# A change to a kernel

A Trainium2 kernel in raw Bass. Each change is traced through the code before it is run; then its result is given, and at the end why.

## The inputs

From the reference program:

~~~python
kernel_name = 'mk_perceiver_d1_seqx_r4_c2b384'
~~~

The reference program's inputs, by name, type and shape:

~~~text
x: float32 [32, 32, 256]
ctx_1024: float32 [32, 257, 256]
L0_xattn_Wq: float32 [256, 256]
L0_xattn_bq: float32 [256]
L0_xattn_Wk: float32 [256, 256]
L0_xattn_bk: float32 [256]
L0_xattn_Wv: float32 [256, 256]
L0_xattn_bv: float32 [256]
L0_attn_Wq: float32 [256, 1024]
L0_attn_Wk: float32 [256, 1024]
L0_attn_Wv: float32 [256, 1024]
L0_attn_Wo: float32 [1024, 256]
L0_attn_W_feat: float32 [64, 128]
L0_ffn_w1: float32 [1024, 256]
L0_ffn_w2: float32 [256, 1024]
~~~

## The kernel

This version passes the check below. Parts that the changes do not touch are left out, as marked.

~~~python
from contextlib import ExitStack
import concourse.bass as bass
import numpy as np
from concourse import mybir
F32 = mybir.dt.float32
F32R = mybir.dt.float32r
BF16 = mybir.dt.bfloat16
ALU = mybir.AluOpType
ACT = mybir.ActivationFunctionType
AX = mybir.AxisListType
P = 128
B, T, D = 32, 32, 256
L = 257
NG = B * T // P
BG = P // T
PT = 2 * T
DC = D // P
H, HD, NF = 16, 64, 128
E = H * HD
HALF_E = E // 2
PAIRS = H // 2
STEPS = 2 * PAIRS
HALF = NG // 2
TOK = HALF * P
VW = HD + 1
HID = 4 * D
HC = HID // P
LN_EPS, DEN_EPS, Q_EPS = 1e-5, 1e-6, 1e-5
ROUND = 12582912.0
CB = 3
LAST = NG - 1
def build(nc, x, ctx, ctxT, xWq, bq, xWk, bk, xWvT, bv, aWq, aWk, aWv, aWo, Wf, w1T, w2T,
          ident_d, mask_d, seq_d, out):
    with ExitStack() as stack:
        def sem(name):
            return stack.enter_context(nc.semaphore(name))
        def bank(name, shape, dt=F32):
            return stack.enter_context(nc.psum_tensor(name, shape, dt))
        base = (nc.sbuf_base + 63) // 64 * 64
        size = {F32: 4, F32R: 4, BF16: 2}
        class Region:
            def __init__(self, at):
                self.at = at
            def take(self, name, shape, dt=F32):
                t = nc.alloc_sbuf_tensor_at(name, shape, dt, offset=self.at)
                self.at += (int(np.prod(shape[1:])) * size[dt] + 31) // 32 * 32
                return t
        keep = Region(base)
        res = keep.take("res", [P, NG, D])
        nT_hi = keep.take("nT_hi", [P, DC, NG * P], F32R)
        nT_lo = keep.take("nT_lo", [P, DC, NG * P], F32R)
        wp_raw = keep.take("wp_raw", [P, 2, DC, P])
        w1q = keep.take("w1q", [P, DC, HID], BF16)
        w2q = keep.take("w2q", [P, HC, D], BF16)
        ident = keep.take("ident", [P, P])
        identb = keep.take("identb", [P, P], BF16)
        mask = keep.take("mask", [P, PT])
        feat = keep.take("feat", [P, NF])
        feat_hi = keep.take("feat_hi", [P, NF], F32R)
# ... lines 60 to 71 left out
        qsc = keep.take("qsc", [P, 8, NG])
        den = keep.take("den", [P, 2, 2 * HALF])
        rden = keep.take("rden", [P, 2, 2 * HALF])
        bqk = keep.take("bqk", [P, 4, DC])
        spare = keep.take("spare", [P, 2])
        v_aug = Region(keep.at)
        keep_v = v_aug
        va = keep_v.take("va", [P, NG, H, VW])
        z = Region(keep_v.at)
        phi = [[[z.take(f"phi{h}{t}{hd}", [P, TOK]) for hd in range(2)] for t in range(2)] for h in range(2)]
        wv_hi = keep_v.take("wv_hi", [P, DC, E], F32R)
        wv_lo = keep_v.take("wv_lo", [P, DC, E], F32R)
        ctx_at = keep_v.at
        z = Region(ctx_at)
        cT = [z.take(f"cT{i}", [P, DC, BG, L]) for i in range(CB)]
        cn = [z.take(f"cn{i}", [P, BG, 2, D]) for i in range(CB)]
        end_ctx = z.at
        z = Region(ctx_at)
        y = z.take("y", [P, NG, E])
        wo = z.take("wo", [P, HC, D])
        wo_hi = z.take("wo_hi", [P, HC, D], F32R)
        work_at = max(end_ctx, z.at)
        z2 = Region(work_at)
        x_hi = [[z2.take(f"x_hi{h}{t}", [P, TOK], F32R) for t in range(2)] for h in range(2)]
        x_lo = [[z2.take(f"x_lo{h}{t}", [P, TOK], F32R) for t in range(2)] for h in range(2)]
        sq_hi = [[z2.take(f"sq_hi{h}{t}", [P, TOK], F32R) for t in range(2)] for h in range(2)]
        sq_lo = [[z2.take(f"sq_lo{h}{t}", [P, TOK], F32R) for t in range(2)] for h in range(2)]
        sq = [[z2.take(f"sq{h}{t}", [P, TOK]) for t in range(2)] for h in range(2)]
        w1_raw = z2.take("w1_raw", [P, DC, HID])
        w2_raw = z2.take("w2_raw", [P, HC, D])
        smk = [z2.take(f"smk{h}", [P, 2 * HALF, PT]) for h in range(2)]
        z = Region(work_at)
        wv_raw = z.take("wv_raw", [P, DC, E])
        xwq = z.take("xwq", [P, DC, D])
        xwk = z.take("xwk", [P, DC, D])
        xwv = z.take("xwv", [P, DC, D])
        bvb = z.take("bvb", [P, D])
        m_hi = z.take("m_hi", [P, DC, D], F32R)
        m_lo = z.take("m_lo", [P, DC, D], F32R)
        v1b = z.take("v1b", [P, D + 2])
        xn = z.take("xn", [P, HALF, D])
        xT_hi = z.take("xT_hi", [P, DC, TOK], F32R)
        xT_lo = z.take("xT_lo", [P, DC, TOK], F32R)
        qkT = [z.take(f"qkT{i}", [P, DC, TOK]) for i in range(2)]
        prob = [z.take(f"prob{i}", [P, L + 3]) for i in range(2)]
        pT = z.take("pT", [P, 2, P])
        cl = z.take("cl", [P, NG, D])
        z.at = max(z.at, z2.at - 2 * size[F32] * 2 * HALF * PT)
        xn2 = [z.take(f"xn2_{i}", [P, D]) for i in range(2)]
        z.at = max(z.at, z2.at)
        xwv_hi = z.take("xwv_hi", [P, DC, D], F32R)
        xwv_lo = z.take("xwv_lo", [P, DC, D], F32R)
        av = z.take("av", [P, D])
        avT_hi = z.take("avT_hi", [P, DC, P], F32R)
        avT_lo = z.take("avT_lo", [P, DC, P], F32R)
        wo_lo = Region(z2.at).take("wo_lo", [P, HC, D], F32R)
        z3 = Region(work_at)
        yT_hi = [z3.take(f"yT_hi{i}", [P, HC, P], F32R) for i in range(2)]
        yT_lo = [z3.take(f"yT_lo{i}", [P, HC, P], F32R) for i in range(2)]
        xn3 = z3.take("xn3", [P, D])
        xr3 = z3.take("xr3", [P, D])
        aq = z3.take("aq", [P, D], BF16)
        aqT = z3.take("aqT", [P, DC, P], BF16)
        hid = [z3.take(f"hid{i}", [P, HID]) for i in range(2)]
        hr = z3.take("hr", [P, HID])
        hq = z3.take("hq", [P, HID], BF16)
        hqT = z3.take("hqT", [P, HC, P], BF16)
        hr_last = z3.take("hr_last", [P, HID])
        hqT_last = z3.take("hqT_last", [P, HC, P], BF16)
        fin = [z3.take(f"fin{i}", [P, D]) for i in range(2)]
        top = max(z.at, z2.at, z3.at)
        assert top <= nc.sbuf_usable_end, (top, nc.sbuf_usable_end)
        b0, b1, b2, b3 = (bank(f"b{i}", [P, 512]) for i in range(4))
        b45 = bank("b45", [P, 2, 512])
        b67 = bank("b67", [P, 2, 512])
        b4, b5, b6, b7 = b45[:, 0, :], b45[:, 1, :], b67[:, 0, :], b67[:, 1, :]
        def load_last(eng, b, g0, g1):
            eng.dma_start(cl[T * b:T * (b + 1), g0:g1, :], ctx[:, 2 * P, :].rearrange(
                "(g b) d -> b g d", b=BG)[b:b + 1, g0:g1].broadcast_to([T, g1 - g0, D])
                ).then_inc(ld_cl[(g0 + 1) // 2], 16)
        def qk_bank(j, m):
            return (b7, b6)[m][:, 0:D] if j < 2 else b7[:, m * D:(m + 1) * D]
        def out_bank(g):
            return b2[:, 0:D] if g == LAST - 1 else b7[:, 0:D]
        def proj_bank(s, t):
            return ((b5, b7), (b4, b6))[s][t] if s < 2 else (b0, b1)[t][:]
        ld_x = [sem(f"ld_x{i}") for i in range(3)]
        ld_cl = [sem(f"ld_cl{i}") for i in range(3)]
        ld_m, ld_bq, ld_bk, ld_ident, ld_bv = (sem(n) for n in ("ld_m", "ld_bq", "ld_bk", "ld_ident", "ld_bv"))
        ld_c, ld_wv, ld_xwv, ld_w1, ld_w2, ld_qk, ld_wo = (
            sem(n) for n in ("ld_consts", "ld_wv", "ld_xwv", "ld_w1", "ld_w2",
                             "ld_qk", "ld_wo"))
        ld_cT = [sem(f"ld_cT{i}") for i in range(CB)]
# ... lines 165 to 171 left out
        wv_h, wv_l = sem("wv_h"), sem("wv_l")
        split1, w_sum, w_bc, w_scale, w_half, w_low, w_quant = (
            sem(n) for n in ("split1", "w_sum", "w_bc", "w_scale", "w_half", "w_low", "w_quant"))
        ln_var = [sem(f"ln_var{i}") for i in range(3)]
        ln_rstd = [sem(f"ln_rstd{i}") for i in range(3)]
        ln_out = [sem(f"ln_out{i}") for i in range(3)]
        t_sum = sem("t_sum")
        xT_mm, xT_h, xT_l = sem("xT_mm"), sem("xT_h"), sem("xT_l")
        qk_mm, qk_cp = sem("qk_mm"), sem("qk_cp")
        sc_mm, sc_bias, sc_exp = sem("sc_mm"), sem("sc_bias"), sem("sc_exp")
        pT_mm, pT_cp = sem("pT_mm"), sem("pT_cp")
        av_mm, av_cp, avT_mm, avT_h, avT_l = (sem(n) for n in ("av_mm", "av_cp", "avT_mm", "avT_h", "avT_l"))
        wv_mm, x1_cp = sem("wv_mm"), sem("x1_cp")
        nT_mm, nT_h, nT_l = sem("nT_mm"), sem("nT_h"), sem("nT_l")
        v_mm, v_cp = sem("v_mm"), sem("v_cp")
        w_split, wo_split = sem("w_split"), sem("wo_split")
        a_mm = sem("a_mm")
        x_h, x_l = sem("x_h"), sem("x_l")
        sq_f, sq_h, sq_l = sem("sq_f"), sem("sq_h"), sem("sq_l")
        f_mm, f_exp = sem("f_mm"), sem("f_exp")
        s_mm, s_mask = sem("s_mm"), sem("s_mask")
        n_mm, n_den, n_rden, n_y = (sem(n) for n in ("n_mm", "n_den", "n_rden", "n_y"))
        out_scale = [sem(f"out_scale{i}") for i in range(2)]
        yT_mm, yT_a, yT_d, o_mm, x2_cp = (sem(n) for n in ("yT_mm", "yT_a", "yT_d", "o_mm", "x2_cp"))
        a_scale, ar_r, aq_r, aqT_mm, aqT_cp = (sem(n) for n in ("a_scale", "ar_r", "aq_r", "aqT_mm", "aqT_cp"))
        h_mm, h_act, h_scale, hr_r, hq_r, hqT_mm, hqT_cp, f2_mm, fin_r = (
            sem(n) for n in ("h_mm", "h_act", "h_scale", "hr_r", "hq_r", "hqT_mm", "hqT_cp", "f2_mm", "fin_r"))
        hr_d, hT_mm, hT_a, hT_d = (sem(n) for n in ("hr_d", "hT_mm", "hT_a", "hT_d"))
        block = stack.enter_context(nc.Block())
        @block.sync
        def _(sp):
            def load_cT(g):
                if g >= CB:
                    sp.wait_ge(sc_mm, g - CB + 1)
                sp.dma_start(cT[g % CB][:], ctxT[:, BG * g:BG * (g + 1), :].rearrange(
                    "(c p) b k -> p c b k", p=P)).then_inc(ld_cT[g % CB], 16)
            def load_cn(g):
                if g >= CB:
                    sp.wait_ge(av_mm, g - CB + 1)
                sp.dma_start(cn[g % CB][:], ctx[BG * g:BG * (g + 1), 0:2 * P, :].rearrange(
                    "b (p c) d -> p b c d", c=2)).then_inc(ld_cn[g % CB], 16)
            def load_pair(p):
                for t, w in enumerate((aWq, aWk)):
                    sp.dma_start(wp_raw[:, t], w.rearrange("(c p) n -> p c n", p=P)[:, :, p * P:(p + 1) * P]
                                 ).then_inc(ld_qk, 16)
            def load_x(n, g0, g1):
                sp.dma_start(res[:, g0:g1, :], x.rearrange("(g p) d -> p g d", p=P)[:, g0:g1, :]).then_inc(ld_x[n], 16)
            load_x(0, 0, 2)
            sp.dma_start(xwk[:], xWk.rearrange("(c p) d -> p c d", p=P)).then_inc(ld_m, 16)
            load_x(1, 2, 4)
            load_cT(0)
            load_cn(0)
            sp.dma_start(cT[1][:], ctxT[:, BG:2 * BG, :].rearrange("(c p) b k -> p c b k", p=P)).then_inc(ld_cT[1], 16)
            load_x(2, 4, NG)
            sp.dma_start(cn[1][:], ctx[BG:2 * BG, 0:2 * P, :].rearrange("b (p c) d -> p b c d", c=2)
                         ).then_inc(ld_cn[1], 16)
            sp.dma_start(cT[2][:], ctxT[:, 2 * BG:3 * BG, :].rearrange("(c p) b k -> p c b k", p=P)
                         ).then_inc(ld_cT[2], 16)
            sp.dma_start(cn[2][:], ctx[2 * BG:3 * BG, 0:2 * P, :].rearrange("b (p c) d -> p b c d", c=2)
                         ).then_inc(ld_cn[2], 16)
            for b in range(BG):
                load_last(sp, b, 2, 4)
            load_cT(3)
            sp.dma_start(wv_raw[:], aWv.rearrange("(c p) n -> p c n", p=P)).then_inc(ld_wv, 16)
            load_cn(3)
            load_cT(4)
            for b in range(BG):
                load_last(sp, b, 4, NG)
            load_cn(4)
            for g in range(5, NG):
                if g == NG - 2:
                    load_pair(0)
                    sp.dma_start(mask[:], mask_d).then_inc(ld_c, 16)
                    sp.dma_start(feat[0:HD, :], Wf).then_inc(ld_c, 16)
                    sp.dma_start(feat[HD:P, :], Wf).then_inc(ld_c, 16)
                load_cT(g)
                load_cn(g)
            sp.wait_ge(av_cp, NG)
            sp.dma_start(w1_raw[:], w1T.rearrange("(c p) n -> p c n", p=P)).then_inc(ld_w1, 16)
            sp.dma_start(w2_raw[:], w2T.rearrange("(c p) n -> p c n", p=P)).then_inc(ld_w2, 16)
            sp.dma_start(wo[:], aWo.rearrange("(c p) n -> p c n", p=P)).then_inc(ld_wo, 16)
            for p in range(1, PAIRS):
                sp.wait_ge(w_split, p * 4)
                load_pair(p)
            outv = out.rearrange("(g p) d -> g p d", p=P)
            for g in range(NG):
                sp.wait_ge(fin_r, g + 1)
                sp.dma_start(outv[g], fin[g % 2][:]).then_inc(stored[g % 2], 16)
            for s in stored:
                sp.wait_ge(s, 16 * NG // 2)
        @block.gpsimd
        def _(pool):
            nc.gpsimd.memset(ones[:], 1.0).then_inc(setup_pool, 1)
            nc.gpsimd.memset(va[:, :, :, HD:VW], 1.0).then_inc(setup_pool, 1)
            def x_rstd(j):
                pool.wait_ge(ln_var[0], j + 1)
                nc.gpsimd.tensor_tensor(lnr[:, 0, 2 * j:2 * j + 2], lnv[:, 0, 2 * j:2 * j + 2],
                                        mh[:, 0:2], ALU.pow).then_inc(ln_rstd[0], 1)
            def add_bias(g):
                pool.wait_ge(ln_out[0], g + 1)
                if g == 0:
                    pool.wait_ge(ld_bv, 16)
                nc.gpsimd.tensor_tensor(res[:, g, :], res[:, g, :], bvb[:], ALU.add).then_inc(res_b, 1)
            def rstd(n, g):
                pool.wait_ge(ln_var[n], g + 1)
                nc.gpsimd.tensor_tensor(lnr[:, n, g:g + 1], lnv[:, n, g:g + 1], mh[:, 0:1],
                                        ALU.pow).then_inc(ln_rstd[n], 1)
            pool.wait_ge(setup_dve, 1)
            x_rstd(0)
            x_rstd(1)
            pool.wait_ge(ln_out[0], 4)
            pool.wait_ge(ld_xwv, 16)
            nc.gpsimd.tensor_copy(xwv_hi[:], xwv[:]).then_inc(split1, 1)
            pool.wait_ge(split1, 1)
            for c in range(DC):
                nc.gpsimd.tensor_tensor(xwv_lo[:, c], xwv[:, c], xwv_hi[:, c].bitcast(F32),
# ... lines 288 to 291 left out
            def split_pair(p, waits):
                pool.wait_ge(ld_qk, p * 32 + 32)
                for t in range(2):
                    if waits is not None:
                        pool.wait_ge(a_mm, waits + t)
                    nc.gpsimd.tensor_copy(wp_hi[:, t], wp_raw[:, t]).then_inc(w_split, 1)
                    pool.wait_ge(w_split, p * 4 + 2 * t + 1)
                    nc.gpsimd.tensor_tensor(wp_lo[:, t], wp_raw[:, t], wp_hi[:, t].bitcast(F32),
                                            ALU.subtract).then_inc(w_split, 1)
            for g in range(NG):
# ... lines 302 to 304 left out
                if g < 4:
                    pool.wait_ge(ln_out[1], g + 1)
                if g == 0:
                    add_bias(3)
# ... lines 309 to 313 left out
            def squares_low(s):
                for t in range(2):
                    pool.wait_ge(sq_f, 2 * s + t + 1)
                    pool.wait_ge(sq_h, 2 * s + t + 1)
                    if s >= 2:
                        pool.wait_ge(f_mm, 4 * (s - 2) + 2 * t + 2)
                    nc.gpsimd.tensor_tensor(sq_lo[s % 2][t][:], sq[s % 2][t][:], sq_hi[s % 2][t][:].bitcast(F32),
                                            ALU.subtract).then_inc(sq_l, 1)
            def quantise_w(k):
                n, at = k // 4, slice(512 * (k % 4), 512 * (k % 4 + 1))
                raw = (w1_raw, w2_raw)[n][:].rearrange("p c n -> p (c n)")[:, at]
                dst = (w1q, w2q)[n][:].rearrange("p c n -> p (c n)")[:, at]
                if k == 0:
                    pool.wait_ge(w_half, 2)
                nc.gpsimd.tensor_scalar(dst, raw, wsum[:, 6 + n:7 + n], None, ALU.is_lt).then_inc(w_low, 1)
                pool.wait_ge(w_low, 2 * k + 1)
                nc.gpsimd.tensor_scalar(raw, raw, wsum[:, 4 + n:5 + n], None, ALU.is_gt).then_inc(w_low, 1)
                pool.wait_ge(w_low, 2 * k + 2)
                nc.gpsimd.tensor_tensor(dst, raw, dst, ALU.subtract).then_inc(w_quant, 1)
            def split_wo(k):
                if k == 0:
                    pool.wait_ge(ld_wo, 16)
                at = slice(2 * k, 2 * k + 2)
                nc.gpsimd.tensor_copy(wo_hi[:, at], wo[:, at]).then_inc(wo_split, 1)
                pool.wait_ge(wo_split, 2 * k + 1)
                nc.gpsimd.tensor_tensor(wo_lo[:, at], wo[:, at], wo_hi[:, at].bitcast(F32),
                                        ALU.subtract).then_inc(wo_split, 1)
            for s in range(STEPS):
                if s % 2 == 1 and s // 2 + 1 < PAIRS:
                    split_pair(s // 2 + 1, 2 * s + 1)
                squares_low(s)
                if s in (2, 4, 6, 8):
                    split_wo(s // 2 - 1)
                if s % 2 == 0 and s >= 4:
                    quantise_w(s // 2 - 2)
            quantise_w(6)
            quantise_w(7)
            def round_a(g):
                pool.wait_ge(a_scale, g + 1)
                if g >= 1:
                    pool.wait_ge(aq_r, g)
                nc.gpsimd.tensor_scalar(xr3[:], xn3[:], qsc[:, 2, g:g + 1], ROUND, ALU.mult, ALU.add).then_inc(ar_r, 1)
            def round_h(g):
                pool.wait_ge(h_scale, g + 1)
                if g >= 1:
                    pool.wait_ge(hq_r, g)
                nc.gpsimd.tensor_scalar(hr[:], hid[g % 2][:], qsc[:, 6, g:g + 1], ROUND, ALU.mult,
                                        ALU.add).then_inc(hr_r, 1)
            def output_scale(k, n, g, ready):
                pool.wait_ge(ready, g + 1)
                nc.gpsimd.tensor_tensor(qsc[:, k + 3, g:g + 1], qsc[:, k + 1, g:g + 1], wsum[:, 2 + n:3 + n],
                                        ALU.mult).then_inc(out_scale[n], 1)
            for i in range(NG + 1):
                if i < NG:
# ... lines 368 to 376 left out
        def _(act):
            def copy(dst, src):
                return nc.scalar.activation(dst, src, ACT.Copy)
            def xT(j):
                act.wait_ge(xT_mm, j + 1)
                if j >= 2:
                    act.wait_ge(qk_mm, 2 * j - 2)
                copy(xT_hi[:, :, (j % 2) * 2 * P:(j % 2 + 1) * 2 * P], b5.rearrange("p (c n) -> p c n", c=DC)
                     ).then_inc(xT_h, 1)
            def qk(j):
                at = (j % 2) * 2 * P
                for m in range(DC):
                    act.wait_ge(qk_mm, 2 * j + m + 1 if j < 2 else 2 * j + 2)
                    if j == 0 and m == 0:
                        act.wait_ge(u_cp, 1)
                    nc.scalar.activation(qkT[j // 2][:, m, at:at + 2 * P], qk_bank(j, m), ACT.Identity,
                                         bias=bqk[:, 2, m:m + 1]).then_inc(qk_cp, 1)
            def exp(g):
                act.wait_ge(sc_bias, g + 1)
                if g >= 2:
                    act.wait_ge(pT_mm, g - 1)
                    act.wait_ge(av_cp, g - 1)
                nc.scalar.activation(prob[g % 2][:, 0:L], b1[:, 0:L], ACT.Exp, bias=sm[:, 2, g:g + 1],
                                     accum_out=sm[:, 3, g:g + 1]).then_inc(sc_exp, 1)
            def pTc(g):
                act.wait_ge(pT_mm, g + 1)
                if g >= 1:
                    act.wait_ge(av_mm, g)
                copy(pT[:], b3[:, 0:2 * P]).then_inc(pT_cp, 1)
            def avT(g):
                act.wait_ge(avT_mm, g + 1)
                if g >= 1:
                    act.wait_ge(wv_mm, g)
                copy(avT_hi[:], b4[:, D:2 * D]).then_inc(avT_h, 1)
            def nT(g):
                act.wait_ge(nT_mm, g + 1)
                copy(nT_hi[:, :, g * P:(g + 1) * P], b3[:, D:2 * D]).then_inc(nT_h, 1)
            def vcopy(g, hh):
                act.wait_ge(v_mm, 2 * g + hh + 1)
                if g == 0:
                    act.wait_ge(setup_pool, 2)
                copy(va[:, g, hh * 8:hh * 8 + 8, 0:HD], (b2[:], b6)[hh].rearrange("p (h d) -> p h d", d=HD)
                     ).then_inc(v_cp, 1)
            def weight_sum(n, raw, junk_out, load):
                act.wait_ge(load, 16)
                nc.scalar.activation(junk_out, raw, ACT.Abs, accum_out=wsum[:, n:n + 1]).then_inc(w_sum, 1)
            def squares(s, *ts):
                for t in ts or (0, 1):
                    act.wait_ge(a_mm, s * 2 + 1 + t)
                    if s >= 2:
                        act.wait_ge(sq_l, 2 * (s - 2) + t + 1)
                        act.wait_ge(f_mm, 4 * (s - 2) + 2 * t + 2)
                    nc.scalar.activation(sq[s % 2][t][:], proj_bank(s, t), ACT.Square).then_inc(sq_f, 1)
                    nc.scalar.activation(sq_hi[s % 2][t][:], proj_bank(s, t), ACT.Square).then_inc(sq_h, 1)
            def split_wv(hh):
                if hh == 0:
                    act.wait_ge(ld_wv, 16)
                cols = slice(HALF_E * hh, HALF_E * (hh + 1))
                copy(wv_hi[:, :, cols], wv_raw[:, :, cols]).then_inc(wv_h, 1)
# ... lines 436 to 440 left out
            for b in range(BG):
                load_last(act, b, 0, 2)
            act.dma_start(bvb[:], bv.rearrange("(a d) -> a d", a=1).broadcast_to([P, D])).then_inc(ld_bv, 16)
            act.wait_ge(m_mm, 1)
            copy(m_hi[:], b4.rearrange("p (c d) -> p c d", c=DC)).then_inc(m_h, 1)
# ... lines 446 to 475 left out
            def features(s, *ts):
                if s >= 2:
                    act.wait_ge(s_mm, s - 1)
                for t in ts or (0, 1):
                    for a in range(2):
                        act.wait_ge(f_mm, 4 * s + 2 * t + a + 1)
                        nc.scalar.activation(phi[s % 2][t][a][:], (b2, b3)[a][:], ACT.Exp).then_inc(f_exp, 1)
            for i in range(1, STEPS + 1):
                if i == 1:
                    features(0, 0)
                if i < STEPS:
                    squares(i)
                if i == 1:
# ... lines 489 to 491 left out
                if i == 1:
                    weight_sum(0, w1_raw[:], w1q[:], ld_w1)
                if i == 2:
                    weight_sum(1, w2_raw[:], w2q[:], ld_w2)
            def yTc(g, c):
                if g >= 2:
                    act.wait_ge(o_mm, g - 1)
                act.wait_ge(yT_mm, 2 * g + c + 1)
                copy(yT_hi[g % 2][:, 4 * c:4 * c + 4, :], (b0, b1)[c][:]).then_inc(yT_a, 1)
            def cast_a(g):
                act.wait_ge(ar_r, g + 1)
                if g >= 1:
                    act.wait_ge(aqT_mm, g)
                nc.scalar.activation(aq[:], xr3[:], ACT.Copy, bias=-ROUND).then_inc(aq_r, 1)
            def aqTc(g):
                act.wait_ge(aqT_mm, g + 1)
                if g >= 1:
                    act.wait_ge(h_mm, 2 * g)
                copy(aqT[:], b3[:].bitcast(BF16)[:, 0:D]).then_inc(aqT_cp, 1)
            def gelu(g):
                if g >= 2:
                    act.wait_ge(hr_r, g - 1)
                act.wait_ge(out_scale[0], g + 1)
                for c in range(2):
                    act.wait_ge(h_mm, 2 * g + c + 1)
                    nc.scalar.activation(hid[g % 2][:, 512 * c:512 * c + 512], b45[:, c, :], ACT.Gelu,
                                         scale=qsc[:, 3, g:g + 1]).then_inc(h_act, 1)
            def cast_h(g):
                act.wait_ge(hr_r, g + 1)
                if g >= 1:
                    act.wait_ge(hqT_mm, g)
                nc.scalar.activation(hq[:], hr[:], ACT.Copy, bias=-ROUND).then_inc(hq_r, 1)
            def hqTc(g):
                act.wait_ge(hqT_mm, g + 1)
                if g >= 1:
                    act.wait_ge(f2_mm, g)
                copy(hqT[:], b6.bitcast(BF16)).then_inc(hqT_cp, 1)
            def late_hqTc(g, c):
                act.wait_ge(hT_mm, 2 * (g - LAST + 1) + c + 1)
                if g < LAST:
                    act.wait_ge(f2_mm, g)
                nc.scalar.activation((hqT, hqT_last)[g - LAST + 1][:, 4 * c:4 * c + 4, :],
                                     (b0[:], b1[:], b4)[2 * (g - LAST + 1) + c], ACT.Copy, bias=-ROUND
                                     ).then_inc(hT_a, 1)
            nc.scalar.activation(spare[:], ones[:, 0:2], ACT.Gelu)
            yTc(0, 0)
            yTc(0, 1)
            act.wait_ge(s_mask, STEPS)
            for i in range(NG + 1):
                if i + 1 < NG:
                    yTc(i + 1, 0)
                if 0 <= i - 1 < LAST:
                    cast_a(i - 1)
                    aqTc(i - 1)
                if 0 <= i - 3 < LAST - 1:
                    hqTc(i - 3)
                if i + 1 < NG:
                    yTc(i + 1, 1)
                if 0 <= i - 1 < NG:
                    gelu(i - 1)
                if 0 <= i - 2 < LAST - 1:
                    cast_h(i - 2)
            late_hqTc(LAST - 1, 0)
            late_hqTc(LAST - 1, 1)
            late_hqTc(LAST, 0)
        @block.vector
        def _(dve):
            count = [0]
            def link(ins):
                count[0] += 1
                ins.then_inc(dve_step, 1)
                dve.wait_ge(dve_step, count[0])
            def mark(ins):
                count[0] += 1
                ins.then_inc(dve_step, 1)
            def settle():
                dve.wait_ge(dve_step, count[0])
# ... lines 569 to 577 left out
            def normalise(dst, n, g):
                dve.wait_ge(ln_rstd[n], g // 2 + 1 if n == 0 else g + 1)
                return nc.vector.tensor_scalar(dst, res[:, g, :], lnm[:, n, g, 0:1], lnr[:, n, g:g + 1],
                                               ALU.subtract, ALU.mult)
            def x_norm(g):
                if g >= HALF:
                    dve.wait_ge(xT_mm, (g - HALF) // 2 + 1)
                    dve.wait_ge(t_sum, g - HALF + 1)
                normalise(xn[:, g % HALF, :], 0, g).then_inc(ln_out[0], 1)
            def xT(j):
                dve.wait_ge(xT_h, j + 1)
                if j >= 2:
                    dve.wait_ge(qk_mm, 2 * j - 2)
                at = slice((j % 2) * 2 * P, (j % 2 + 1) * 2 * P)
                nc.vector.tensor_tensor(xT_lo[:, :, at], b5.rearrange("p (c n) -> p c n", c=DC),
                                        xT_hi[:, :, at].bitcast(F32), ALU.subtract).then_inc(xT_l, 1)
            def t_dot(g):
                dve.wait_ge(ln_out[0], g + 1)
                dve.wait_ge(xT_mm, g // 2 + 1)
                nc.vector.tensor_tensor_reduce(xn[:, g % HALF, :], xn[:, g % HALF, :], v1b[:, 0:D], 1.0, 0.0, ALU.mult,
                                               ALU.add, sm[:, 6, g:g + 1]).then_inc(t_sum, 1)
            def t_bias(j):
                t_dot(2 * j)
                t_dot(2 * j + 1)
                dve.wait_ge(t_sum, 2 * j + 2)
                link(nc.vector.tensor_scalar(sm[:, 5, 2 * j:2 * j + 2], sm[:, 6, 2 * j:2 * j + 2],
                                             v1b[:, D:D + 1], None, ALU.add))
# ... lines 605 to 625 left out
            def avT(g):
                dve.wait_ge(avT_h, g + 1)
                if g >= 1:
                    dve.wait_ge(wv_mm, g)
                nc.vector.tensor_tensor(avT_lo[:], b4[:, D:2 * D], avT_hi[:].bitcast(F32),
                                        ALU.subtract).then_inc(avT_l, 1)
            def softmax_bias(g):
                dve.wait_ge(sc_mm, g + 1)
                link(nc.vector.tensor_reduce(sm[:, 0, g:g + 1], b1[:, 0:L], AX.X, ALU.max))
                link(nc.vector.tensor_tensor(sm[:, 1, g:g + 1], sm[:, 0, g:g + 1], sm[:, 5, g:g + 1], ALU.add))
                nc.vector.tensor_tensor(sm[:, 2, g:g + 1], sm[:, 5, g:g + 1], sm[:, 1, g:g + 1],
                                        ALU.subtract).then_inc(sc_bias, 1)
            def avc(g):
                dve.wait_ge(av_mm, g + 1)
                if g >= 1:
                    dve.wait_ge(avT_mm, g)
                if g in (0, 2, 4):
                    dve.wait_ge(ld_cl[g // 2], 16 * BG)
                nc.vector.scalar_tensor_tensor(out=av[:], in0=cl[:, g, :], scalar=prob[g % 2][:, L - 1:L],
                                               in1=b4[:, 0:D], op0=ALU.mult, op1=ALU.add).then_inc(av_cp, 1)
            def x1(g):
                dve.wait_ge(wv_mm, g + 1)
                dve.wait_ge(res_b, g + 1)
                nc.vector.scalar_tensor_tensor(out=res[:, g, :], in0=b0[:, 0:D], scalar=sm[:, 4, g:g + 1],
                                               in1=res[:, g, :], op0=ALU.mult, op1=ALU.add).then_inc(x1_cp, 1)
            def x2_norm(g):
                if g >= 2:
                    dve.wait_ge(nT_mm, g - 1)
                normalise(xn2[g % 2][:], 1, g).then_inc(ln_out[1], 1)
            def nT(g):
                dve.wait_ge(nT_h, g + 1)
                nc.vector.tensor_tensor(nT_lo[:, :, g * P:(g + 1) * P], b3[:, D:2 * D].rearrange("p (c n) -> p c n", c=DC),
                                        nT_hi[:, :, g * P:(g + 1) * P].bitcast(F32), ALU.subtract).then_inc(nT_l, 1)
            def inverse_sum(g):
                dve.wait_ge(sc_exp, g + 1)
                mark(nc.vector.reciprocal(sm[:, 4, g:g + 1], sm[:, 3, g:g + 1]))
            def weight_scales():
                dve.wait_ge(w_bc, 1)
                nc.vector.tensor_scalar(wsum[:, 2:4], b5[:, 508:510], 1.0 / (D * HID), Q_EPS, ALU.mult,
                                        ALU.max).then_inc(w_scale, 1)
                dve.wait_ge(w_scale, 1)
                for at, half in ((4, 0.5), (6, -0.5)):
                    nc.vector.tensor_scalar(wsum[:, at:at + 2], wsum[:, 2:4], half, None, ALU.mult).then_inc(w_half, 1)
            def copies(s, *ts):
                for t in ts or (0, 1):
                    dve.wait_ge(sq_h, 2 * s + t + 1)
                    if s >= 2:
                        dve.wait_ge(f_mm, 4 * (s - 2) + 2 * t + 2)
                    nc.vector.tensor_copy(x_hi[s % 2][t][:], proj_bank(s, t)).then_inc(x_h, 1)
                    dve.wait_ge(x_h, 2 * s + t + 1)
                    nc.vector.tensor_tensor(x_lo[s % 2][t][:], proj_bank(s, t), x_hi[s % 2][t][:].bitcast(F32),
                                            ALU.subtract).then_inc(x_l, 1)
            def split_features():
                link(nc.vector.tensor_copy(feat_hi[:], feat[:]))
                mark(nc.vector.tensor_tensor(feat_lo[:], feat[:], feat_hi[:].bitcast(F32), ALU.subtract))
            def split_wv_low(hh, c):
                dve.wait_ge(wv_h, hh + 1)
                cols = slice(HALF_E * hh, HALF_E * (hh + 1))
                nc.vector.tensor_tensor(wv_lo[:, c, cols], wv_raw[:, c, cols], wv_hi[:, c, cols].bitcast(F32),
                                        ALU.subtract).then_inc(wv_l, 1)
# ... lines 686 to 720 left out
                    x_norm(4)
                    x_norm(5)
                if i == 2:
                    split_wv_low(0, 0)
                    split_wv_low(0, 1)
                if i == 3:
                    x_norm(6)
                    x_norm(7)
                if i == 6:
                    nc.vector.tensor_copy(identb[:], ident[:]).then_inc(id_cp, 1)
                    dve.wait_ge(ld_c, 48)
                    split_features()
                if i == NG + 1:
                    copies(0, 1)
            def masked(s):
                dve.wait_ge(s_mm, s + 1)
                if s >= 2:
                    dve.wait_ge(n_mm, s - 1)
                nc.vector.tensor_tensor(
                    smk[s % 2][:], b45[:, s % 2, :].rearrange("p (g n) -> p g n", n=PT),
                    mask[:].rearrange("p (a n) -> p a n", a=1).broadcast_to([P, 2 * HALF, PT]),
                    ALU.mult).then_inc(s_mask, 1)
            def outputs(s):
                h, pair = s % 2, s // 2
                dve.wait_ge(n_mm, s + 1)
                acc = b67[:, :, 0:HALF * VW].rearrange("p a (g n) -> p a g n", n=VW)
                d4 = den[:, h, :].rearrange("p (a g o) -> p a g o", a=2, o=1)
                nc.vector.tensor_scalar(d4, acc[:, :, :, HD:VW], DEN_EPS, None, ALU.add).then_inc(n_den, 1)
                dve.wait_ge(n_den, s + 1)
                nc.vector.reciprocal(rden[:, h, :], den[:, h, :]).then_inc(n_rden, 1)
                dve.wait_ge(n_rden, s + 1)
                for a in range(2):
                    nc.vector.tensor_tensor(
                        y[:, HALF * h:HALF * (h + 1), pair * P + a * HD:pair * P + (a + 1) * HD], acc[:, a, :, 0:HD],
                        rden[:, h, HALF * a:HALF * (a + 1)].rearrange("p (g o) -> p g o", o=1).broadcast_to([P, HALF, HD]),
                        ALU.mult).then_inc(n_y, 1)
            for i in range(1, STEPS):
                copies(i)
                if i == 4:
                    weight_scales()
                if i >= 2:
                    masked(i - 2)
                if i >= 3:
                    outputs(i - 3)
            def yTc(g, c):
                if g >= 2:
                    dve.wait_ge(o_mm, g - 1)
                dve.wait_ge(yT_a, 2 * g + c + 1)
                nc.vector.tensor_tensor(yT_lo[g % 2][:, 4 * c:4 * c + 4, :].rearrange("p c n -> p (c n)"),
                                        (b0, b1)[c][:], yT_hi[g % 2][:, 4 * c:4 * c + 4, :].bitcast(F32).rearrange(
                                            "p c n -> p (c n)"), ALU.subtract).then_inc(yT_d, 1)
            masked(STEPS - 2)
            outputs(STEPS - 3)
            outputs(STEPS - 2)
            masked(STEPS - 1)
            yTc(0, 0)
            yTc(0, 1)
            outputs(STEPS - 1)
            def x2(g):
                dve.wait_ge(o_mm, g + 1)
                nc.vector.tensor_tensor(res[:, g, :], b2[:, 0:D], res[:, g, :], ALU.add).then_inc(x2_cp, 1)
                dve.wait_ge(x2_cp, g + 1)
                stats(2, g, g + 1)
            def scales(k, g, ready):
                link(nc.vector.tensor_scalar(qsc[:, k + 1, g:g + 1], qsc[:, k, g:g + 1], Q_EPS, 1.0 / 127.0,
                                             ALU.max, ALU.mult))
                nc.vector.reciprocal(qsc[:, k + 2, g:g + 1], qsc[:, k + 1, g:g + 1]).then_inc(ready, 1)
            def quant_a(g):
# ... lines 789 to 791 left out
                dve.wait_ge(ln_out[2], g + 1)
                link(nc.vector.tensor_reduce(qsc[:, 0, g:g + 1], xn3[:], AX.X, ALU.max, apply_absolute_value=True))
                scales(0, g, a_scale)
                if g == LAST:
                    dve.wait_ge(a_scale, g + 1)
                    dve.wait_ge(aq_r, g)
                    nc.vector.tensor_scalar(xr3[:], xn3[:], qsc[:, 2, g:g + 1], ROUND, ALU.mult,
                                            ALU.add).then_inc(ar_r, 1)
            def late_aqTc(g):
                dve.wait_ge(aqT_mm, g + 1)
                dve.wait_ge(h_mm, 2 * g)
                nc.vector.tensor_scalar(aqT[:], b3[:, 0:D].rearrange("p (c n) -> p c n", n=P), -ROUND, None,
                                        ALU.add).then_inc(aqT_cp, 1)
            def quant_h(g):
                dve.wait_ge(h_act, 2 * g + 2)
                link(nc.vector.tensor_reduce(qsc[:, 4, g:g + 1], hid[g % 2][:], AX.X, ALU.max,
                                             apply_absolute_value=True))
                scales(4, g, h_scale)
                if g == LAST:
                    dve.wait_ge(h_scale, g + 1)
                    for c in range(2):
                        at = slice(512 * c, 512 * c + 512)
                        nc.vector.tensor_scalar(hr_last[:, at], hid[g % 2][:, at], qsc[:, 6, g:g + 1], ROUND, ALU.mult,
                                                ALU.add).then_inc(hr_d, 1)
            def late_hqTc():
                dve.wait_ge(hT_mm, 4)
                nc.vector.tensor_scalar(hqT_last[:, HC // 2:HC, :], b5.rearrange("p (c n) -> p c n", n=P), -ROUND, None,
                                        ALU.add).then_inc(hT_d, 1)
            def final(g):
                dve.wait_ge(f2_mm, g + 1)
                dve.wait_ge(out_scale[1], g + 1)
                if g >= 2:
                    dve.wait_ge(stored[g % 2], 16 * (g // 2))
                nc.vector.scalar_tensor_tensor(out=fin[g % 2][:], in0=out_bank(g), scalar=qsc[:, 7, g:g + 1],
                                               in1=res[:, g, :], op0=ALU.mult, op1=ALU.add).then_inc(fin_r, 1)
            for i in range(NG):
                if i < 3:
# ... lines 829 to 849 left out
        def _(pe):
            def three(acc, l_hi, l_lo, r_hi, r_lo, first, last):
                pe.matmul(acc, l_hi, r_lo, start=first, stop=False)
                pe.matmul(acc, l_lo, r_hi, start=False, stop=False)
                return pe.matmul(acc, l_hi, r_hi, start=False, stop=last)
            def warm(n):
                for _ in range(n):
                    pe.matmul(b2[:, D:D + P], ones[:], ones[:], start=True, stop=True)
# ... lines 858 to 865 left out
            def bias_u():
                pe.wait_ge(ld_bq, 16)
                for m in range(DC):
                    for c in range(DC):
                        mm = pe.matmul(b2[:, 2 * m:2 * m + 2], xwk[:, c, m * P:(m + 1) * P],
                                       bqk[:, 0, c:c + 1].broadcast_to([P, 2]), start=(c == 0), stop=(c == DC - 1))
                mm.then_inc(u_mm, 1)
# ... lines 873 to 917 left out
            def pTt(g):
                pe.wait_ge(sc_exp, g + 1)
                if g >= 1:
                    pe.wait_ge(pT_cp, g)
                if g >= 2:
                    pe.wait_ge(nT_l, g - 1)
                for c in range(2):
                    mm = pe.transpose(b3[:, c * P:(c + 1) * P], prob[g % 2][:, c:2 * P:2], ident[:])
                mm.then_inc(pT_mm, 1)
# ... lines 927 to 936 left out
            def avTt(g):
                pe.wait_ge(av_cp, g + 1)
                if g >= 1:
                    pe.wait_ge(avT_l, g)
                for c in range(DC):
                    mm = pe.transpose(b4[:, D + c * P:D + (c + 1) * P], av[:, c * P:(c + 1) * P], ident[:])
                mm.then_inc(avT_mm, 1)
# ... lines 944 to 953 left out
            def nT(g):
                pe.wait_ge(ln_out[1], g + 1)
                pe.wait_ge(pT_cp, min(g + 2, NG))
                if g >= 1:
                    pe.wait_ge(nT_l, g)
                for c in range(DC):
                    mm = pe.transpose(b3[:, D + c * P:D + (c + 1) * P], xn2[g % 2][:, c * P:(c + 1) * P], ident[:])
                mm.then_inc(nT_mm, 1)
            def values(g, hh):
                pe.wait_ge(nT_l, g + 1)
# ... lines 964 to 973 left out
            def project(s, h, ts=(0, 1)):
                for t in ts:
                    if s >= 2 and h == 0:
                        pe.wait_ge(w_split, 2 * s + 2 * t + 2)
                    for c in range(DC):
                        mm = three(proj_bank(s, t), wp_hi[:, t, c, :], wp_lo[:, t, c, :],
                                   nT_hi[:, c, TOK * h:TOK * (h + 1)], nT_lo[:, c, TOK * h:TOK * (h + 1)],
                                   c == 0, c == DC - 1)
                    mm.then_inc(a_mm, 1)
# ... lines 983 to 1024 left out
            def exponents(s, t):
                h = s % 2
                pe.wait_ge(x_l, 2 * s + t + 1)
                pe.wait_ge(sq_l, 2 * s + t + 1)
                terms = ((feat_hi, x_hi[h][t]), (feat_lo, x_hi[h][t]), (feat_hi, x_lo[h][t]),
                         (neg_half, sq_hi[h][t]), (neg_half, sq_lo[h][t]))
                for n, (w, v) in enumerate(terms):
                    for a in range(2):
                        if n == 0 and 4 * s + 2 * t + a >= 2:
                            pe.wait_ge(f_exp, 4 * s + 2 * t + a - 1)
                        rows = slice(HD * a, HD * (a + 1))
                        mm = pe.matmul((b2, b3)[a][:], w[rows, :], v[rows, :], start=(n == 0), stop=(n == 4))
                        if n == 4:
                            mm.then_inc(f_mm, 1)
            def attention(s):
                h = s % 2
                pe.wait_ge(f_exp, 4 * s + 4)
                if s >= 2:
                    pe.wait_ge(s_mask, s - 1)
                for a in range(2):
                    for g in range(HALF):
                        for b in range(P // PT):
                            at = slice(g * P + b * PT, g * P + (b + 1) * PT)
                            mm = pe.matmul(b45[PT * b:PT * (b + 1), h, (a * HALF + g) * PT:(a * HALF + g + 1) * PT],
                                           phi[h][1][a][:, at], phi[h][0][a][:, at], start=True, stop=True)
                mm.then_inc(s_mm, 1)
            def numerators(s):
                h, pair = s % 2, s // 2
                pe.wait_ge(s_mask, s + 1)
                if s >= 1:
                    pe.wait_ge(n_y, 2 * s)
                for g in range(HALF):
                    for b, a in ((0, 0), (1, 1), (0, 1), (1, 0)):
                        keys = slice(PT * b, PT * (b + 1))
                        mm = pe.matmul(b67[keys, a, g * VW:(g + 1) * VW], smk[h][keys, a * HALF + g, :],
                                       va[keys, HALF * h + g, pair * 2 + a, :], start=True, stop=True)
                mm.then_inc(n_mm, 1)
            pe.wait_ge(v_cp, 2 * NG - 1)
            exponents(0, 0)
            pe.wait_ge(v_cp, 2 * NG)
            project(1, 1)
            exponents(0, 1)
            for i in range(2, STEPS):
                if i > 2:
                    pe.wait_ge(x_l, 2 * i)
                    pe.wait_ge(sq_h, 2 * i)
                project(i, i % 2)
                if i == 4:
                    pe.wait_ge(w_sum, 2)
                    pe.wait_ge(s_mask, 2)
                    pe.matmul(b5[:, 508:510], ones[:], wsum[:, 0:2], start=True, stop=True).then_inc(w_bc, 1)
                exponents(i - 1, 0)
                if i == 2:
                    pe.wait_ge(x_l, 4)
                if i == 5:
                    pe.wait_ge(w_scale, 1)
                attention(i - 2)
                if i >= 3:
                    numerators(i - 3)
                exponents(i - 1, 1)
            def yTt(g, c):
                pe.wait_ge(n_y, 4 * PAIRS - 2 if g < HALF else 4 * PAIRS)
                if g >= 1:
                    pe.wait_ge(yT_d, 2 * g - 1 + c)
                for k in range(4):
                    mm = pe.transpose((b0, b1)[c][:, k * P:(k + 1) * P], y[:, g, (4 * c + k) * P:(4 * c + k + 1) * P],
                                      ident[:])
                mm.then_inc(yT_mm, 1)
            exponents(STEPS - 1, 0)
            attention(STEPS - 2)
            numerators(STEPS - 3)
            exponents(STEPS - 1, 1)
            numerators(STEPS - 2)
            attention(STEPS - 1)
            yTt(0, 0)
            yTt(0, 1)
            numerators(STEPS - 1)
            def project_out(g):
                if g == 0:
                    pe.wait_ge(wo_split, 8)
                if g >= 1:
                    pe.wait_ge(x2_cp, g)
                for c in range(HC):
                    if c % 4 == 0:
                        pe.wait_ge(yT_d, 2 * g + 1 + c // 4)
                    mm = three(b2[:, 0:D], yT_hi[g % 2][:, c, :], yT_lo[g % 2][:, c, :], wo_hi[:, c, :],
                               wo_lo[:, c, :], c == 0, c == HC - 1)
                mm.then_inc(o_mm, 1)
            def aqTt(g):
# ... lines 1114 to 1116 left out
                for c in range(DC):
                    at = slice(c * P, (c + 1) * P)
                    if g < LAST:
                        mm = pe.transpose(b3[:].bitcast(BF16)[:, at], aq[:, at], identb[:])
# ... lines 1121 to 1123 left out
            def layer1(g):
                pe.wait_ge(aqT_cp, g + 1)
                if g == 0:
                    pe.wait_ge(w_quant, 4)
                for hh in range(2):
                    if g >= 1:
# ... lines 1130 to 1134 left out
            def hqTt(g):
                pe.wait_ge(hq_r, g + 1)
                if g >= 1:
                    pe.wait_ge(hqT_cp, g)
                for c in range(HC):
                    mm = pe.transpose(b6.bitcast(BF16)[:, c * P:(c + 1) * P], hq[:, c * P:(c + 1) * P], identb[:])
                mm.then_inc(hqT_mm, 1)
# ... lines 1142 to 1153 left out
            def layer2(g):
                if g == 0:
                    pe.wait_ge(w_quant, 8)
                if g < LAST - 1:
                    pe.wait_ge(hqT_cp, g + 1)
# ... lines 1159 to 1172 left out
            def keep_warm(n):
                pe.wait_ge(hqT_cp, LAST - 1)
                for _ in range(n):
                    pe.matmul(b6[:, 0:P], ones[:], ones[:], start=True, stop=True)
# ... lines 1177 to 1200 left out
def kernel(**inputs):
# ... lines 1202 to 1220 left out
    for name, v in data.items():
        v = np.ascontiguousarray(v)
        arrays[f"in_{name}"] = v
        args[name] = nc.dram_tensor(f"in_{name}", v.shape, F32, kind="ExternalInput").ap()
    args["out"] = nc.dram_tensor("out", (B * T, D), F32, kind="ExternalOutput").ap()
# ... lines 1226 to 1229 left out
~~~

## The check

Each version is built for the chip and then run in the instruction-level simulator with its race detector on. The run must end, and the outputs must be finite and agree with the reference within bounds. A version can fail by a data race, a semaphore race, a deadlock, NaN or inf, wrong values, a read of memory that it has not written, or a refusal by the build. The simulator fills memory that was never written with NaN and refuses most reads of bytes that still belong to an earlier tile.

## Change 1, to the kernel above

~~~diff
--- before.py
+++ after.py
@@ -97,9 +97,10 @@
         sq_hi = [[z2.take(f"sq_hi{h}{t}", [P, TOK], F32R) for t in range(2)] for h in range(2)]
         sq_lo = [[z2.take(f"sq_lo{h}{t}", [P, TOK], F32R) for t in range(2)] for h in range(2)]
         sq = [[z2.take(f"sq{h}{t}", [P, TOK]) for t in range(2)] for h in range(2)]
+        w2_raw = z2.take("w2_raw", [P, HC, D])
+        smk = [z2.take(f"smk{h}", [P, 2 * HALF, P // PT, PT]) for h in range(2)]
+        wo_lo = Region(z2.at).take("wo_lo", [P, HC, D], F32R)
         w1_raw = z2.take("w1_raw", [P, DC, HID])
-        w2_raw = z2.take("w2_raw", [P, HC, D])
-        smk = [z2.take(f"smk{h}", [P, 2 * HALF, PT]) for h in range(2)]
         z = Region(work_at)
         wv_raw = z.take("wv_raw", [P, DC, E])
         xwq = z.take("xwq", [P, DC, D])
@@ -116,15 +117,13 @@
         prob = [z.take(f"prob{i}", [P, L + 3]) for i in range(2)]
         pT = z.take("pT", [P, 2, P])
         cl = z.take("cl", [P, NG, D])
-        z.at = max(z.at, z2.at - 2 * size[F32] * 2 * HALF * PT)
+        z.at = max(z.at, z2.at - 2 * size[F32] * 2 * HALF * P - size[F32] * DC * HID)
         xn2 = [z.take(f"xn2_{i}", [P, D]) for i in range(2)]
-        z.at = max(z.at, z2.at)
         xwv_hi = z.take("xwv_hi", [P, DC, D], F32R)
         xwv_lo = z.take("xwv_lo", [P, DC, D], F32R)
         av = z.take("av", [P, D])
         avT_hi = z.take("avT_hi", [P, DC, P], F32R)
         avT_lo = z.take("avT_lo", [P, DC, P], F32R)
-        wo_lo = Region(z2.at).take("wo_lo", [P, HC, D], F32R)
         z3 = Region(work_at)
         yT_hi = [z3.take(f"yT_hi{i}", [P, HC, P], F32R) for i in range(2)]
         yT_lo = [z3.take(f"yT_lo{i}", [P, HC, P], F32R) for i in range(2)]
@@ -189,7 +188,7 @@
         x_h, x_l = sem("x_h"), sem("x_l")
         sq_f, sq_h, sq_l = sem("sq_f"), sem("sq_h"), sem("sq_l")
         f_mm, f_exp = sem("f_mm"), sem("f_exp")
-        s_mm, s_mask = sem("s_mm"), sem("s_mask")
+        s_mm, s_mask, s_zero = sem("s_mm"), sem("s_mask"), sem("s_zero")
         n_mm, n_den, n_rden, n_y = (sem(n) for n in ("n_mm", "n_den", "n_rden", "n_y"))
         out_scale = [sem(f"out_scale{i}") for i in range(2)]
         yT_mm, yT_a, yT_d, o_mm, x2_cp = (sem(n) for n in ("yT_mm", "yT_a", "yT_d", "o_mm", "x2_cp"))
@@ -247,9 +246,10 @@
                 load_cT(g)
                 load_cn(g)
             sp.wait_ge(av_cp, NG)
-            sp.dma_start(w1_raw[:], w1T.rearrange("(c p) n -> p c n", p=P)).then_inc(ld_w1, 16)
             sp.dma_start(w2_raw[:], w2T.rearrange("(c p) n -> p c n", p=P)).then_inc(ld_w2, 16)
             sp.dma_start(wo[:], aWo.rearrange("(c p) n -> p c n", p=P)).then_inc(ld_wo, 16)
+            sp.wait_ge(nT_mm, NG)
+            sp.dma_start(w1_raw[:], w1T.rearrange("(c p) n -> p c n", p=P)).then_inc(ld_w1, 16)
             for p in range(1, PAIRS):
                 sp.wait_ge(w_split, p * 4)
                 load_pair(p)
@@ -333,6 +333,7 @@
             def split_wo(k):
                 if k == 0:
                     pool.wait_ge(ld_wo, 16)
+                    pool.wait_ge(w_quant, 4)
                 at = slice(2 * k, 2 * k + 2)
                 nc.gpsimd.tensor_copy(wo_hi[:, at], wo[:, at]).then_inc(wo_split, 1)
                 pool.wait_ge(wo_split, 2 * k + 1)
@@ -342,8 +343,8 @@
                 if s % 2 == 1 and s // 2 + 1 < PAIRS:
                     split_pair(s // 2 + 1, 2 * s + 1)
                 squares_low(s)
-                if s in (2, 4, 6, 8):
-                    split_wo(s // 2 - 1)
+                if s in (11, 12, 13, 14):
+                    split_wo(s - 11)
                 if s % 2 == 0 and s >= 4:
                     quantise_w(s // 2 - 2)
             quantise_w(6)
@@ -536,7 +537,7 @@
             nc.scalar.activation(spare[:], ones[:, 0:2], ACT.Gelu)
             yTc(0, 0)
             yTc(0, 1)
-            act.wait_ge(s_mask, STEPS)
+            act.wait_ge(s_mask, 2 * STEPS)
             for i in range(NG + 1):
                 if i + 1 < NG:
                     yTc(i + 1, 0)
@@ -736,10 +737,17 @@
                 dve.wait_ge(s_mm, s + 1)
                 if s >= 2:
                     dve.wait_ge(n_mm, s - 1)
-                nc.vector.tensor_tensor(
-                    smk[s % 2][:], b45[:, s % 2, :].rearrange("p (g n) -> p g n", n=PT),
-                    mask[:].rearrange("p (a n) -> p a n", a=1).broadcast_to([P, 2 * HALF, PT]),
-                    ALU.mult).then_inc(s_mask, 1)
+                for b in range(P // PT):
+                    keys = slice(PT * b, PT * (b + 1))
+                    nc.vector.tensor_tensor(
+                        smk[s % 2][keys, :, b, :], b45[keys, s % 2, :].rearrange("p (g n) -> p g n", n=PT),
+                        mask[keys].rearrange("p (a n) -> p a n", a=1).broadcast_to([PT, 2 * HALF, PT]),
+                        ALU.mult).then_inc(s_mask, 1)
+            def clear_scores():
+                dve.wait_ge(nT_h, NG)
+                for h in range(2):
+                    for b in range(P // PT):
+                        nc.vector.memset(smk[h][PT * b:PT * (b + 1), :, 1 - b, :], 0.0).then_inc(s_zero, 1)
             def outputs(s):
                 h, pair = s % 2, s // 2
                 dve.wait_ge(n_mm, s + 1)
@@ -756,6 +764,8 @@
                         ALU.mult).then_inc(n_y, 1)
             for i in range(1, STEPS):
                 copies(i)
+                if i == 1:
+                    clear_scores()
                 if i == 4:
                     weight_scales()
                 if i >= 2:
@@ -1040,7 +1050,7 @@
                 h = s % 2
                 pe.wait_ge(f_exp, 4 * s + 4)
                 if s >= 2:
-                    pe.wait_ge(s_mask, s - 1)
+                    pe.wait_ge(s_mask, 2 * (s - 1))
                 for a in range(2):
                     for g in range(HALF):
                         for b in range(P // PT):
@@ -1050,14 +1060,17 @@
                 mm.then_inc(s_mm, 1)
             def numerators(s):
                 h, pair = s % 2, s // 2
-                pe.wait_ge(s_mask, s + 1)
+                pe.wait_ge(s_mask, 2 * s + 2)
+                if s == 0:
+                    pe.wait_ge(s_zero, 4)
                 if s >= 1:
                     pe.wait_ge(n_y, 2 * s)
-                for g in range(HALF):
-                    for b, a in ((0, 0), (1, 1), (0, 1), (1, 0)):
-                        keys = slice(PT * b, PT * (b + 1))
-                        mm = pe.matmul(b67[keys, a, g * VW:(g + 1) * VW], smk[h][keys, a * HALF + g, :],
-                                       va[keys, HALF * h + g, pair * 2 + a, :], start=True, stop=True)
+                for a in range(2):
+                    for g in range(HALF):
+                        for b in range(P // PT):
+                            mm = pe.matmul(b67[PT * b:PT * (b + 1), a, g * VW:(g + 1) * VW],
+                                           smk[h][:, a * HALF + g, b, :], va[:, HALF * h + g, pair * 2 + a, :],
+                                           start=True, stop=True)
                 mm.then_inc(n_mm, 1)
             pe.wait_ge(v_cp, 2 * NG - 1)
             exponents(0, 0)
@@ -1071,7 +1084,7 @@
                 project(i, i % 2)
                 if i == 4:
                     pe.wait_ge(w_sum, 2)
-                    pe.wait_ge(s_mask, 2)
+                    pe.wait_ge(s_mask, 4)
                     pe.matmul(b5[:, 508:510], ones[:], wsum[:, 0:2], start=True, stop=True).then_inc(w_bc, 1)
                 exponents(i - 1, 0)
                 if i == 2:
~~~

### Trace

1. The diff, hunk by hunk.
- Layout: `w2_raw` takes the first slot after `sq`. `smk` becomes `[P, 8, 2, 64]`. `wo_lo` is placed at the `z2.at` where `w1_raw` then also starts.
- `xn2` starts at a new bound, the second `z.at = max(...)` is removed, and the old `wo_lo` is removed.
- New semaphore `s_zero`.
- SP: the `w1_raw` load moves after `w2_raw` and `wo`, behind `nT_mm >= NG`.
- Pool: `split_wo(0)` also waits `w_quant >= 4`, and the splits move to s = 11..14.
- ACT: `s_mask` wait is now `2 * STEPS`.
- DVE: `masked` makes two half-partition writes with two increments. `clear_scores` does four memsets.
- PE: `attention` waits `2 * (s - 1)`. `numerators` waits `2 * s + 2` and `s_zero`, and uses K=128. The i == 4 wait becomes 4.

2. Layout in bytes per partition from `work_at`. The constants are NG=8, HALF=4, TOK=512, DC=2, HC=8. The five x/sq groups take 5 × 8192 = 40960.
- New z2: w2_raw 40960–49152, smk0 49152–53248, smk1 53248–57344, wo_lo and w1_raw both 57344–65536.
- z: wv_raw to 8192, xwq 10240, xwk 12288, xwv 14336, bvb 15360, m_hi/m_lo 19456, v1b 20512, xn 24608, xT_hi/lo 32800, qkT 40992, prob 43104, pT 44128, cl 52320.
- The new bound is 65536 − 8192 − 8192 = 49152, so the max stays 52320.
- xn2 takes 52320–54368, xwv_hi to 56416, xwv_lo to 58464, av 59488, avT_hi 60512, avT_lo 61536.
- The old z ended at 68608 and the new top is 65536, so space shrinks.

3. w2_raw (40960–49152) lies over the end of qkT, prob, pT and most of cl. Can the load clobber a live tile? SP waits `av_cp >= 8`. `avc(7)` reads cl and prob after `av_mm >= 8`, which follows the pT reads and the scores. This is the range the old w1_raw took, behind the same wait. xn2 starts at 52320, above it. Closed by `sp.wait_ge(av_cp, NG)`.

4. w1_raw (57344–65536) lies over the tail of xwv_lo, av and both avT tiles. These are still live after av_cp 8, because the transpose `avTt(7)` reads av and the wv product of g=7 reads the others. The load waits `nT_mm >= 8`. `nT(7)` on PE waits `ln_out[1] >= 8`, which DVE raises by `x2_norm(7)`. That normalisation needs the residual from `x1(7)`, which waits `wv_mm >= 8`. The line order around it is partly left out (`stats` too), but x2 normalises the res that x1 writes. PE's completed wv reads therefore precede the DMA. Closed.

5. smk0 lies over the end of cl and xn2[0]. smk1 lies over xn2, xwv_hi and the first part of xwv_lo. The first writer is now `clear_scores`, behind `dve.wait_ge(nT_h, NG)`. ACT's nT_h 8 follows nT_mm 8, so every transpose of xn2 has completed. The chain of step 4 covers the xwv tiles. cl's last read raises av_cp 8, which PE waits in `avTt(7)` before wv_mm 8. Everything under smk is retired before the memsets.

6. Who writes every byte of smk before K=128 reads it? `masked` writes partitions 0–63 block 0 and 64–127 block 1. The memsets write partitions 0–63 block 1 and 64–127 block 0, for both h, which makes four increments. `numerators(0)` waits `s_zero >= 4` and `s_mask >= 2`. `numerators(1)` reads smk1, whose zeros are among the same four and whose masks give s_mask 4. Later masks never touch the zero blocks. The union is the full tile and no NaN is read.

7. Arithmetic. For b=0 the output rows 0–63 sum over 128 keys of `smk[:, j, 0, :]`. Keys 64–127 are zero there and `va` is finite, with all its rows written by `vcopy` and the ones memset. The result equals the old 64-key sum. va is complete because PE waits `v_cp, 2 * NG`. Indices `a * HALF + g` and `pair * 2 + a` are unchanged.

8. Legality. Outputs are 64 partitions at 0 or 64, 65 fp32 columns, inside one bank of b67. Operands start at partition 0, the same form as `attention`. Each matmul is start and stop, so a cleared written-bit in a shared bank costs nothing, since nothing accumulates. The Trainium skill's PSUM page says a first matmul clears bits, not data. Different row tiles no longer meet in a bank, because every matmul uses all rows. In `masked`, the PSUM input, the mask and the output start in the same quadrant (0 or 64). The memset pattern is [64][8][64] fp32 in SBUF, which is legal on VectorE.

9. s_mask counts, two per step from DVE in order.
- `attention(2)` overwrites b45 bank 0 after s_mask 2, which is masked(0) complete. `attention(15)` needs 28 = 2 × 14, masked(13).
- i == 4: b5 columns 508:510 wait 4, masked(1) complete. The later attention(3) waits `w_scale`.
- `numerators(15)` waits 32, the total for 16 steps. ACT waits 32 too.
- `masked(s)` rewrites smk after n_mm s−1, numerators(s−2) complete.
No early or unreachable threshold appears among the printed lines.

10. wo_lo aliases w1_raw. Pool runs quantise_w(k) at s = 4, 6, 8, 10 for k = 0..3. At s = 10 w_quant reaches 4, and split_wo(0) runs at s = 11 after waiting for 4. Could ACT's `weight_sum(0)` still read w1_raw? quantise_w(0) waits `w_half`, after `w_bc`, after `w_sum >= 2`, so no. The k values 0..3 cover wo columns 0..8 and end at wo_split 8, which `project_out(0)` awaits. The earlier GpSimd caution about separate cores is met by the semaphore wait.

11. Is the longer life of w2_raw safe against z3? z3 gives hqT_last 39936–41984 and fin 41984–44032, which overlap w2_raw. That tile is read until quantise_w(7), where the old occupant ended at w_quant 4. fin[0] is written by `final(0)` after f2_mm 1, and `layer2(0)` waits `w_quant >= 8`. hqT_last's ACT writes come after `late_hqTc(LAST - 1)`, which waits f2_mm 6, and DVE's after final(0)-era waits. hr_last ends at 39936, below w2_raw. Closed by `pe.wait_ge(w_quant, 8)`.

12. Deadlock over SP. load_pair(1) now queues behind nT_mm 8. nT(7) depends on attention groups, pair 0 and the ctx loads already issued, not on pair 1. Pool needs pair 1 only in its s = 1 step. ACT waits ld_w1 at i == 1, after its nT work. The moved splits wait only on ld_wo and Pool's own past increments. `clear_scores` waits an ACT count reached before step 1 projections finish. No cycle.

13. Bank conflicts. masked(s) reads bank h of b45 while attention(s+1) writes the other. `outputs(s)` reads b67 and numerators(s+1) waits n_y 2(s+1). Reordering loops inside `numerators` moves no wait, and n_mm still marks the last matmul.

14. Weighing. No fault follows from the printed lines. The riskiest new access is the clear and later reload over tiles of the first phase (smk1 over xwv_hi, w1_raw over avT). `dve.wait_ge(nT_h, NG)` and `sp.wait_ge(nT_mm, NG)` close it through wv_mm 8. The remaining doubt is in the left-out lines. The forecast is a pass.

Verdict before the run: it passes the check (chance of passing: 89 in 100).

### Result

The version passed the check. It also gave the right result on a Trainium2 chip.

## Why change 1 passed

A near version failed with a data race:

~~~text
RaceCondition: Single-core race (core 0)
WRITE(fin0_161) without proper synchronization with prior op READ(wo_lo_117) which is PE instruction #1628, but this WRITE is only synchronized with PE instructions through #1620.
Prior Instruction I-4340 :  PE Matmult out=[dt.float32@b2_set:[[512, 128], [1, 256]]] in=[dt.float32r@wo_lo_117_set+256:[[2048, 128], [1, 256]], dt.float32r@yT_hi0_146_set+128:[[1024, 128], [1, 128]]] start_tensor_calc=False stop_tensor_calc=False tile_size=(128, 128) tile_position=(0, 0) 
[cut]
~~~

From that version to this one:

~~~diff
--- before.py
+++ after.py
@@ -98,8 +98,8 @@
         sq_lo = [[z2.take(f"sq_lo{h}{t}", [P, TOK], F32R) for t in range(2)] for h in range(2)]
         sq = [[z2.take(f"sq{h}{t}", [P, TOK]) for t in range(2)] for h in range(2)]
+        w2_raw = z2.take("w2_raw", [P, HC, D])
+        smk = [z2.take(f"smk{h}", [P, 2 * HALF, P // PT, PT]) for h in range(2)]
         wo_lo = Region(z2.at).take("wo_lo", [P, HC, D], F32R)
         w1_raw = z2.take("w1_raw", [P, DC, HID])
-        w2_raw = z2.take("w2_raw", [P, HC, D])
-        smk = [z2.take(f"smk{h}", [P, 2 * HALF, P // PT, PT]) for h in range(2)]
         z = Region(work_at)
         wv_raw = z.take("wv_raw", [P, DC, E])
@@ -118,5 +118,5 @@
         pT = z.take("pT", [P, 2, P])
         cl = z.take("cl", [P, NG, D])
-        z.at = max(z.at, z2.at - 2 * size[F32] * 2 * HALF * P)
+        z.at = max(z.at, z2.at - 2 * size[F32] * 2 * HALF * P - size[F32] * DC * HID)
         xn2 = [z.take(f"xn2_{i}", [P, D]) for i in range(2)]
         xwv_hi = z.take("xwv_hi", [P, DC, D], F32R)
@@ -247,7 +247,8 @@
                 load_cn(g)
             sp.wait_ge(av_cp, NG)
-            sp.dma_start(w1_raw[:], w1T.rearrange("(c p) n -> p c n", p=P)).then_inc(ld_w1, 16)
             sp.dma_start(w2_raw[:], w2T.rearrange("(c p) n -> p c n", p=P)).then_inc(ld_w2, 16)
             sp.dma_start(wo[:], aWo.rearrange("(c p) n -> p c n", p=P)).then_inc(ld_wo, 16)
+            sp.wait_ge(nT_mm, NG)
+            sp.dma_start(w1_raw[:], w1T.rearrange("(c p) n -> p c n", p=P)).then_inc(ld_w1, 16)
             for p in range(1, PAIRS):
                 sp.wait_ge(w_split, p * 4)
~~~

The easiest break is `wo_lo`, which PE reads in every `project_out(g)`, up to the last group. It must not share bytes with a phase-three tile that is rewritten while later groups still run.

From `work_at`, `fin[0]` takes 41984–43008 and z3 ends at 44032. In this version `w2_raw` and both `smk` tiles come before `wo_lo = Region(z2.at).take(...)`, so `wo_lo` lies at 57344–65536, clear of all z3 tiles. Under `fin` now lies `w2_raw`. Its last reader is `quantise_w(7)`, and `pe.wait_ge(w_quant, 8)` in `layer2(0)` precedes the `f2_mm` that `final(0)` awaits.

The near version took `wo_lo` directly after `sq`, at 40960–49152. The message names a read at `wo_lo_117_set+256`: 256 fp32 elements are 1024 bytes, so byte 41984, exactly the start of `fin[0]`. Its output `b2` and operand `yT_hi0` fit chunk c = 1 of `project_out` for an even group. The DVE write was ordered only through PE #1620 and the read is #1628. `final(g)` waits for `f2_mm`, which does not cover a later group's `project_out` (the exact group is likely, not named).

The deciding rule, that a write needs an order after a prior read of the same bytes, comes from the message; the addresses come from the code. The near version on a chip: not run.

The trace in hindsight. Steps 2 and 11 decided it: step 2 puts `wo_lo` at 57344–65536, step 11 puts `fin` at 41984–44032 and closes its overlap with `w2_raw` by `pe.wait_ge(w_quant, 8)`. The trace did not join the two into the check that `wo_lo`, read until the last group, is clear of z3. It named the clears and reloads over first-phase tiles as riskiest, not this. Recounted: z2, z and z3 sums, `s_mask` 28 and 32, `w_quant` 4 at s = 10. Steps 4 and 12 rested partly on left-out lines for the order around `x1(7)`, `x2_norm(7)` and `nT(7)`; step 11 is vague on DVE's `hqT_last` write. The simulator pass settles these for that run, and the chip gave the right result.

To carry over. When a change moves tiles within overlapping SBUF regions, recompute byte ranges and compare the last read of each moved tile, here `wo_lo` in every `project_out`, with the first write of each later-phase tile on the same bytes.
